# A change to a kernel

A Trainium2 kernel in Tile. Each change is traced through the code before it is run; then its result is given, and at the end why.

## The inputs

From the reference program:

~~~python
kernel_name = 'mk_conv_preact_d2_conv_nchw192_5630f3'
~~~

The reference program's inputs, by name, type and shape:

~~~text
x: float32 [4, 192, 128, 128]
L0_conv_conv1_w: float32 [48, 192]
L0_conv_mag_s_w: float32 [16, 16, 3, 3]
L0_conv_mag_s_b: float32 [16]
L0_conv_mag_f_w: float32 [16, 16]
L0_conv_mag_f_b: float32 [16]
L0_conv_mag_w: float32 [16, 16]
L0_conv_mag_b: float32 [16]
L0_conv_pha_w: float32 [16, 16]
L0_conv_pha_b: float32 [16]
L0_conv_conv_0_w: float32 [16, 16]
L0_conv_conv_0_b: float32 [16]
L0_conv_conv_1_w: float32 [16, 16]
L0_conv_conv_1_b: float32 [16]
L0_conv_conv2_w: float32 [192, 48]
L1_conv_ln_g: float32 [192]
L1_conv_ln_b: float32 [192]
L1_conv_in_proj_w: float32 [768, 192]
L1_conv_conv_w: float32 [384, 1, 4]
L1_conv_conv_b: float32 [384]
L1_conv_x_proj_w: float32 [44, 384]
L1_conv_dt_proj_w: float32 [384, 12]
L1_conv_dt_proj_b: float32 [384]
L1_conv_A_log: float32 [384, 16]
L1_conv_Dp: float32 [384]
L1_conv_out_proj_w: float32 [192, 384]
~~~

## The kernel

This version passes the check below. Parts that the changes do not touch are left out, as marked.

~~~python
import math
from contextlib import ExitStack
import numpy as np
import concourse.bass as bass
import concourse.tile as tile
from concourse import mybir
from concourse.masks import make_identity
F32 = mybir.dt.float32
I32 = mybir.dt.int32
AF = mybir.ActivationFunctionType
ALU = mybir.AluOpType
PSUM = bass.MemoryType.PSUM
DRAM = bass.MemoryType.DRAM
S = 128
C = 192
CH = 96
GROUP = 6
NC = 16
L = S // 2 + 1
LO, HI = 19, 109
WIN = HI - LO
DI = 384
NJ = DI // 128
NS = 16
RANK = 12
T = 512
ROWS = 8
PIECE = ROWS * S
NPIECE = S // ROWS
TWO_PI_HI = 6.28125
TWO_PI_MID = 0.0019350051879882812
TWO_PI_LO = 2.0 * math.pi - TWO_PI_HI - TWO_PI_MID
ROUND = 12582912.0
PI_F32 = 3.1415925
def _bc(ap, axis, n):
    a = ap.unsqueeze(axis)
    shape = list(a.shape)
    shape[axis] = n
    return a.to_broadcast(shape)
def _group_stats(nc, small, psum, g_ones, mv, out, eps):
    ps = psum.tile([CH, 512], F32, name="ps")
    nc.tensor.matmul(ps[:, 0:2], g_ones, mv[:, :, 0], start=True, stop=True)
    nc.vector.tensor_scalar(out[:, :, 0], ps[:, 0:2], 1.0 / GROUP, None, ALU.mult)
    d = small.tile([CH, 2], F32, name="gs_d")
# ... lines 45 to 47 left out
    ps2 = psum.tile([CH, 512], F32, name="ps")
    nc.tensor.matmul(ps2[:, 0:2], g_ones, d, start=True, stop=True)
    v = small.tile([CH, 2], F32, name="gs_v")
# ... lines 51 to 53 left out
def _polar(nc, pool, re, im, n):
    def tmp():
        return pool.tile([128, NC * L], F32, name="u")[:, 0:n]
# ... lines 57 to 81 left out
def _from_polar(nc, pool, half_pi, mag, pha, n):
    def tmp():
        return pool.tile([128, NC * L], F32, name="u")[:, 0:n]
# ... lines 85 to 91 left out
    nc.scalar.activation(co, co, AF.Sin, bias=half_pi, scale=-1.0)
# ... lines 93 to 96 left out
def layer0(tc, x, xmid, st2, w):
    nc = tc.nc
    B = x.shape[0]
    with ExitStack() as ctx:
        def pool(name, bufs, **kw):
            return ctx.enter_context(tc.tile_pool(name=name, bufs=bufs, **kw))
        cp = pool("l0c", 1)
        dram = pool("l0d", 2, space=DRAM)
# ... lines 105 to 113 left out
        def const(name):
            src = w[name]
            t = cp.tile(list(src.shape), F32, name="c_" + name)
            nc.sync.dma_start(out=t, in_=src)
            return t
# ... lines 119 to 122 left out
        half_pi = cp.tile([128, 1], F32, name="half_pi")
        nc.vector.memset(half_pi, math.pi / 2)
        magC = cp.tile([128, 18, WIN + 2], F32, name="magC")
        nc.vector.memset(magC, 0.0)
        dmag = []
        zrow = cp.tile([1, S], F32, name="zrow")
        nc.vector.memset(zrow, 0.0)
        for i in range(min(2, B)):
            d = dram.tile([NC * S + 2, S], F32, name=f"dmag{i}", bufs=1)
# ... lines 132 to 134 left out
        def split(v):
            return v.rearrange("(t p) f -> p t f", p=CH)
        def load(b, p):
            xt = xp.tile([CH, 2, PIECE], F32, name="xt")
            src = x[b].rearrange("c h w -> c (h w)")[:, p * PIECE : (p + 1) * PIECE]
            nc.sync.dma_start(out=xt, in_=split(src))
            return xt
        def bn(st, p, xt):
            for t in range(2):
                for q in range(PIECE // 512):
                    nc.vector.bn_stats(
                        st[:, t, p * (PIECE // 512) + q, :], xt[:, t, q * 512 : (q + 1) * 512]
                    )
        def bn_done(st, out):
            mv = sp.tile([CH, 2, 2], F32, name="mv")
            for t in range(2):
                nc.vector.bn_aggr(mv[:, t, :], st[:, t, :, :])
            _group_stats(nc, sp, psA, g_ones, mv, out, 1e-5)
        def normalized(xt, gst):
            xn = xnp.tile([CH, 2, PIECE], F32, name="xn")
            for t in range(2):
                nc.vector.tensor_scalar(
                    xn[:, t, :], xt[:, t, :], gst[:, t, 0:1], gst[:, t, 1:2],
                    ALU.subtract, ALU.mult,
                )
            return xn
        def analyse(xT, c0, cat, lhs, nl, g):
            z = zp.tile([128, 2, 4, S], F32, name="z")[:, :, :, 0:nl]
            for q in range(2):
                ps = psA.tile([128, 512], F32, name="ps")
# ... lines 165 to 172 left out
            for first, second in ((0, 2), (1, 0)):
                ps = psA.tile([128, 512], F32, name="ps")
# ... lines 175 to 179 left out
        def spectrum(xT, c0, cat, lhs, nl, groups):
            n = 4 * nl * len(groups)
            re = up.tile([128, NC * L], F32, name="u")[:, 0:n]
            im = up.tile([128, NC * L], F32, name="u")[:, 0:n]
            for i, g in enumerate(groups):
                pr, pi = analyse(xT, c0, cat, lhs, nl, g)
                at = slice(4 * nl * i, 4 * nl * (i + 1))
                nc.scalar.copy(re[:, at], pr)
                nc.vector.tensor_scalar(im[:, at], pi, 0.0, None, ALU.add)
                yield
            return _polar(nc, up, re, im, n)
        def by_row(d, c0, nch):
            return d[c0 * S : (c0 + nch) * S, :].rearrange("(c k) l -> k c l", k=S)
        def linear(i, rhs, n):
            ps = psA.tile([128, 512], F32, name="ps")
            nc.tensor.matmul(ps[:, 0:n], bd[:, i, :], rhs, start=True, stop=True)
            return ps[:, 0:n]
        def analysis(b, got):
            st = sp.tile([CH, 2, NPIECE * (PIECE // 512), 6], F32, name="st")
# ... lines 199 to 201 left out
            gst = sp.tile([CH, 2, 2], F32, name="gst")
            bn_done(st, gst)
            xT = imp.tile([128, 2 * NC, S], F32, name="img")
            for p in range(NPIECE):
                xn = normalized(load(b, p), gst)
                ps = psA.tile([128, 512], F32, name="ps")
# ... lines 208 to 219 left out
        def branches(b, got):
            xT = got["xT"]
            dm = dmag[b % len(dmag)]
            dp = dram.tile([NC * S, S], F32, name="dp")
# ... lines 224 to 231 left out
            dh = [dram.tile([NC * S, L], F32, name=f"dh{i}") for i in range(2)]
# ... lines 233 to 237 left out
            magQ = qp.tile([128, 18, S], F32, name="magQ")
# ... lines 239 to 254 left out
            df = [dram.tile([NC * S, S], F32, name=f"df{i}") for i in range(2)]
            dpv = dp.rearrange("(p r) l -> p (r l)", r=16)
            for half in range(2):
                n = 8 * S
                mo = up.tile([128, NC * L], F32, name="u")[:, 0:n]
                po = up.tile([128, NC * L], F32, name="u")[:, 0:n]
                ph = up.tile([128, NC * L], F32, name="u")[:, 0:n]
                nc.sync.dma_start(out=ph, in_=dpv[:, half * n : (half + 1) * n])
                for q in range(2):
# ... lines 264 to 266 left out
                    pss = psA.tile([128, 512], F32, name="ps")
# ... lines 268 to 274 left out
                    f = zp.tile([128, 4, S], F32, name="f")
                    s = zp.tile([128, 4, WIN], F32, name="s")
# ... lines 277 to 282 left out
                    nc.vector.scalar_tensor_tensor(
                        s, v, bdb[:, 0:1], _bc(rm[:, 0, rows], 2, WIN), ALU.add, ALU.mult
                    )
                    nc.vector.tensor_add(fc, fc, s)
                    nc.scalar.activation(
                        mo[:, at], linear(10, f, 512), AF.Identity, bias=bdb[:, 2:3]
                    )
                    nc.scalar.activation(
                        po[:, at], linear(11, ph[:, at], 512), AF.Identity, bias=bdb[:, 3:4]
                    )
                    yield
                for src, dst in zip(_from_polar(nc, up, half_pi, mo, po, n), df):
                    nc.sync.dma_start(
                        out=dst.rearrange("(p r) l -> p (r l)", r=16)[:, half * n : (half + 1) * n],
                        in_=src,
                    )
            n = NC * L
            di = [dram.tile([NC * S, L], F32, name=f"di{i}") for i in range(2)]
            inner = []
            for src in dh:
                t = up.tile([128, NC * L], F32, name="u")
                nc.sync.dma_start(out=t, in_=src.rearrange("(p r) l -> p (r l)", r=16))
                for q in range(4):
                    at = slice(4 * L * q, 4 * L * (q + 1))
                    nc.scalar.activation(
                        t[:, at], linear(12, t[:, at], 4 * L), AF.Identity, bias=bdb[:, 4:5]
                    )
                inner.append(t)
                yield
            for src, dst in zip(_from_polar(nc, up, half_pi, *inner, n), di):
                nc.sync.dma_start(out=dst.rearrange("(p r) l -> p (r l)", r=16), in_=src)
            img = imp.tile([128, 2 * NC, S], F32, name="img")
            for half in range(2):
                fq = [up.tile([128, NC * L], F32, name="u")[:, 0 : 8 * S] for _ in range(2)]
                fq = [t.rearrange("k (c l) -> k c l", c=8) for t in fq]
                for t, src in zip(fq, df):
                    nc.sync.dma_start(out=t, in_=by_row(src, 8 * half, 8))
                for q in range(4):
                    z = zp.tile([128, 2, 2, S], F32, name="zi")
                    ps = psA.tile([128, 512], F32, name="ps")
                    v = ps.rearrange("p (c r l) -> p c r l", c=2, r=2)
                    for cc in range(2):
                        for r in range(2):
                            nc.tensor.matmul(
                                v[:, cc], fq[r][:, 2 * q + cc, :], fi_cat[:, r], start=r == 0, stop=r == 1
                            )
                    nc.scalar.copy(z, v)
                    ps = psA.tile([128, 512], F32, name="ps")
                    v = ps.rearrange("p (c r l) -> p c r l", c=2, r=2)
                    for cc in range(2):
                        for r in range(2):
                            nc.tensor.matmul(
                                v[:, cc], z[:, cc, r, :], fi_cat[:, r], start=r == 0, stop=r == 1
                            )
                    sq = zp.tile([128, 2, 2, S], F32, name="sq")
                    nc.scalar.activation(sq, v, AF.Square)
                    c = 8 * half + 2 * q
                    nc.gpsimd.tensor_add(img[:, c : c + 2, :], sq[:, :, 0, :], sq[:, :, 1, :])
                    yield
            nc.scalar.activation(img[:, 0:NC, :], img[:, 0:NC, :], AF.Sqrt)
            hq = [up.tile([128, NC * L], F32, name="u") for _ in range(2)]
            hq = [t.rearrange("k (c l) -> k c l", c=NC) for t in hq]
            for t, src in zip(hq, di):
                nc.sync.dma_start(out=t, in_=by_row(src, 0, NC))
            for q in range(4):
                po4 = psA.tile([128, 512], F32, name="ps")
                for e in range(2):
                    z = zp.tile([128, 2, 2, S], F32, name="zi")
                    ps = psA.tile([128, 512], F32, name="ps")
                    v = ps.rearrange("p (c r l) -> p c r l", c=2, r=2)
                    for cc in range(2):
                        for r in range(2):
                            nc.tensor.matmul(
                                v[0:L, cc], hq[r][:, 4 * q + 2 * e + cc, :], ri_cat[:, r],
                                start=r == 0, stop=r == 1,
                            )
                    nc.scalar.copy(z[0:L], v[0:L])
                    for cc in range(2):
                        for r in range(2):
                            at = slice((2 * e + cc) * S, (2 * e + cc + 1) * S)
                            nc.tensor.matmul(
                                po4[:, at], z[0:L, cc, r, :], ri_out[:, r, :], start=r == 0, stop=r == 1
                            )
                nc.vector.tensor_copy(
                    img[:, NC + 4 * q : NC + 4 * q + 4, :], po4.rearrange("p (c l) -> p c l", c=4)
                )
                yield
            dimg = dram.tile([2 * NC, S, S], F32, name="dimg")
            nc.sync.dma_start(out=dimg.rearrange("c h w -> h c w"), in_=img)
            got.update(dimg=dimg)
        def synthesis(b, got):
            gst, dimg = got["gst"], got["dimg"]
            st = sp.tile([CH, 2, NPIECE * (PIECE // 512), 6], F32, name="st")
            dflat = dimg.rearrange("c h w -> c (h w)")
            for p in range(NPIECE):
                xt = load(b, p)
                xn = normalized(xt, gst)
                cat = qp.tile([3 * NC, PIECE], F32, name="cat", bufs=2)
                nc.sync.dma_start(out=cat[NC:, :], in_=dflat[:, p * PIECE : (p + 1) * PIECE])
                x0 = qp.tile([NC, PIECE], F32, name="x0", bufs=2)
                for q in range(PIECE // 512):
                    at = slice(q * 512, (q + 1) * 512)
                    ps = psA.tile([128, 512], F32, name="ps")
                    for t in range(2):
                        nc.tensor.matmul(
                            ps[0:NC], w1T[:, t, 0:NC], xn[:, t, at], start=t == 0, stop=t == 1
                        )
                    nc.scalar.copy(x0[:, at], ps[0:NC])
                    ps = psA.tile([128, 512], F32, name="ps")
                    nc.tensor.matmul(ps[0:NC], c0T, x0[:, at], start=True, stop=True)
                    nc.scalar.activation(cat[0:NC, at], ps[0:NC], AF.Identity, bias=c0b)
                    pr = psB.tile([CH, 2, 512], F32, name="pr")
                    for t in range(2):
                        nc.tensor.matmul(
                            pr[:, t, :], w2T[:, t * CH : (t + 1) * CH], cat[:, at], start=True, stop=True
                        )
                    nc.vector.tensor_add(xt[:, :, at], xt[:, :, at], pr)
                bn(st, p, xt)
                nc.gpsimd.dma_start(
                    out=split(xmid[b][:, p * PIECE : (p + 1) * PIECE]), in_=xt
                )
            bn_done(st, st2[:, b])
        got = [{} for _ in range(B)]
        for _ in analysis(0, got[0]):
            pass
        for b in range(B):
            ahead = analysis(b + 1, got[b + 1]) if b + 1 < B else iter(())
            for _ in branches(b, got[b]):
                next(ahead, None)
            for _ in ahead:
                pass
            synthesis(b, got[b])
def layer1(tc, xmid, out, st2, w, n_tok=S * S):
    nc = tc.nc
    B = len(xmid)
    NCHUNK = n_tok // T
    G = 2
    with ExitStack() as ctx:
        def pool(name, bufs, **kw):
            return ctx.enter_context(tc.tile_pool(name=name, bufs=bufs, **kw))
        cp = pool("l1c", 1)
        dram = pool("l1d", 3, space=DRAM)
        xp = pool("l1x", 3)
        lp = pool("l1l", 1)
        fp = pool("l1f", 2)
        tp = pool("l1t", 2)
        bcp = pool("l1b", 2)
        scp = pool("l1s", 4)
        op = pool("l1o", 1)
        ps1 = pool("l1p", 4, space=PSUM)
        psy = pool("l1y", 4, space=PSUM)
        def const(name):
            src = w[name]
            t = cp.tile(list(src.shape), F32, name="c_" + name)
            nc.sync.dma_start(out=t, in_=src)
            return t
        wiT, ln_g, ln_b, xpT, dtT, dtb = (const(k) for k in ("wiT", "ln_g", "ln_b", "xpT", "dtT", "dtb"))
        cw, cb, dp, woT, A = (const(k) for k in ("cw", "cb", "dp", "woT", "A_log"))
        ident = cp.tile([128, 128], F32, name="ident")
        make_identity(nc, ident)
        ones = cp.tile([128, CH], F32, name="ones")
        nc.vector.memset(ones, 1.0)
        eps = cp.tile([128, 1], F32, name="eps")
        nc.vector.memset(eps, 1e-5)
        bxz = cp.tile([128, 2 * NJ], F32, name="bxz")
        ps = ps1.tile([128, 512], F32, name="ps")
        for m in range(2 * NJ):
            for t in range(2):
                nc.tensor.matmul(
                    ps[:, m : m + 1], wiT[:, t, m * 128 : (m + 1) * 128], ln_b[:, t : t + 1],
                    start=t == 0, stop=t == 1,
                )
        nc.vector.tensor_copy(bxz, ps[:, 0 : 2 * NJ])
        for t in range(2):
            nc.vector.tensor_scalar(wiT[:, t, :], wiT[:, t, :], ln_g[:, t : t + 1], None, ALU.mult)
        nc.scalar.activation(A, A, AF.Exp)
        nc.vector.tensor_scalar(A, A, -1.0, None, ALU.mult)
        dcw = cp.tile([128, NJ, 4, 128], F32, name="dcw")
        ddp = cp.tile([128, NJ, 128], F32, name="ddp")
        for j in range(NJ):
            for k in range(4):
                nc.vector.tensor_scalar(dcw[:, j, k, :], ident, cw[:, j, k : k + 1], None, ALU.mult)
            nc.vector.tensor_scalar(ddp[:, j, :], ident, dp[:, j : j + 1], None, ALU.mult)
        last = {}
        def psum():
            return ps1.tile([128, 512], F32, name="ps")
        def front(i, got):
            b, ch = divmod(i, NCHUNK)
            at = slice(ch * T, (ch + 1) * T)
            xm = xp.tile([CH, 2, T], F32, name="xm")
            nc.sync.dma_start(out=xm, in_=xmid[b][:, at].rearrange("(t p) f -> p t f", p=CH))
            s = lp.tile([CH, 2, T], F32, name="s")
            for t in range(2):
                nc.vector.tensor_scalar(
                    s[:, t, :], xm[:, t, :], st2[:, b, t, 0:1], st2[:, b, t, 1:2],
                    ALU.subtract, ALU.mult,
                )
            mu = psum()
            for t in range(2):
                nc.tensor.matmul(mu[0:CH], ones[0:CH, :], s[:, t, :], start=t == 0, stop=t == 1)
            yield
            nc.vector.scalar_tensor_tensor(
                s, _bc(mu[0:CH], 1, 2), -1.0 / C, s, ALU.mult, ALU.add
            )
            sq = lp.tile([CH, 2, T], F32, name="sq")
            nc.scalar.activation(sq, s, AF.Square)
            yield
            var = psum()
            for q in range(4):
                for t in range(2):
                    nc.tensor.matmul(
                        var[:, q : q + 1], sq[:, t, q * 128 : (q + 1) * 128], ones[0:CH, 0:1],
                        start=t == 0, stop=t == 1,
                    )
            rs = tp.tile([128, 4], F32, name="rs")
            nc.scalar.activation(rs, var[:, 0:4], AF.Sqrt, bias=eps, scale=1.0 / C)
            nc.vector.reciprocal(rs, rs)
            dg = lp.tile([128, 4, 128], F32, name="dg")
            nc.vector.tensor_tensor(dg, _bc(ident, 1, 4), _bc(rs, 2, 128), ALU.mult)
            rb = psum()
            for q in range(4):
                nc.tensor.matmul(
                    rb[0:CH, q * 128 : (q + 1) * 128], ones, dg[:, q, :], start=True, stop=True
                )
            yield
            nc.vector.tensor_tensor(s, s, _bc(rb[0:CH], 1, 2), ALU.mult)
            xs = fp.tile([128, NJ, T + 3], F32, name="xs")
            if ch == 0:
                nc.gpsimd.memset(xs[:, :, 0:3], 0.0)
            else:
                nc.gpsimd.tensor_copy(xs[:, :, 0:3], last["xs"][:, :, T : T + 3])
            last["xs"] = xs
            zs = fp.tile([128, NJ, T], F32, name="zs")
            u = fp.tile([128, NJ, T], F32, name="u")
            def in_proj(m):
                pp = psum()
                for t in range(2):
                    nc.tensor.matmul(
                        pp, wiT[:, t, m * 128 : (m + 1) * 128], s[:, t, :], start=t == 0, stop=t == 1
                    )
                return pp
            for j in range(NJ):
                nc.scalar.activation(xs[:, j, 3:], in_proj(j), AF.Identity, bias=bxz[:, j : j + 1])
            yield
            for j in range(NJ):
                pc = psum()
                for k in range(4):
                    nc.tensor.matmul(
                        pc, dcw[:, j, k, :], xs[:, j, k : k + T], start=k == 0, stop=k == 3
                    )
                nc.scalar.activation(u[:, j, :], pc, AF.Silu, bias=cb[:, j : j + 1])
            for j in range(NJ):
                nc.scalar.activation(
                    zs[:, j, :], in_proj(NJ + j), AF.Silu, bias=bxz[:, NJ + j : NJ + j + 1]
                )
            yield
            px = psum()
            for j in range(NJ):
                nc.tensor.matmul(
                    px[0 : RANK + 2 * NS], xpT[:, j, :], u[:, j, :], start=j == 0, stop=j == NJ - 1
                )
            xd = tp.tile([RANK + 2 * NS, T], F32, name="xd")
            nc.scalar.copy(xd, px[0 : RANK + 2 * NS])
            dbc = dram.tile([2, NS, T], F32, name="dbc")
            nc.sync.dma_start(out=dbc.rearrange("a s t -> (a s) t"), in_=xd[RANK:, :])
            yield
            dt = fp.tile([128, NJ, T], F32, name="dt")
            dtu = fp.tile([128, NJ, T], F32, name="dtu")
            for j in range(NJ):
                pd = psum()
                nc.tensor.matmul(
                    pd, dtT[:, j * 128 : (j + 1) * 128], xd[0:RANK, :], start=True, stop=True
                )
                e = tp.tile([128, T], F32, name="e")
                r = tp.tile([128, T], F32, name="r")
                nc.scalar.activation(e, pd, AF.Abs, bias=dtb[:, j : j + 1])
                nc.scalar.activation(dt[:, j, :], pd, AF.Relu, bias=dtb[:, j : j + 1])
                nc.scalar.activation(e, e, AF.Exp, scale=-1.0)
                nc.vector.tensor_scalar(r, e, 1.0, -1.0, ALU.add, ALU.add)
                nc.gpsimd.tensor_sub(r, e, r)
                nc.scalar.activation(e, e, AF.Ln, bias=1.0)
                nc.gpsimd.tensor_add(r, r, e)
                nc.gpsimd.tensor_add(dt[:, j, :], dt[:, j, :], r)
                nc.gpsimd.tensor_mul(dtu[:, j, :], dt[:, j, :], u[:, j, :])
                yield
            got.update(xm=xm, zs=zs, u=u, dt=dt, dtu=dtu, dbc=dbc)
        def back(i, got):
            b, ch = divmod(i, NCHUNK)
            dt, dtu, u, zs, xm, dbc = (got[k] for k in ("dt", "dtu", "u", "zs", "xm", "dbc"))
            py = [psy.tile([128, T], F32, name="py") for _ in range(NJ)]
            carry = tp.tile([128, NJ, NS], F32, name="carry")
            before = last.get("carry")
            for sg in range(NS // G):
                bc = bcp.tile([128, 2, G, T], F32, name="bc")
                nc.sync.dma_start(
                    out=bc, in_=dbc[:, sg * G : (sg + 1) * G, :].partition_broadcast(128)
                )
                for j in range(NJ):
                    da = scp.tile([128, G, T], F32, name="da")
                    db = scp.tile([128, G, T], F32, name="db")
                    h = scp.tile([128, G, T], F32, name="h")
                    for g in range(G):
                        st = sg * G + g
                        nc.scalar.activation(
                            da[:, g, :], dt[:, j, :], AF.Exp, scale=A[:, j, st : st + 1]
                        )
                    nc.vector.tensor_tensor(db, _bc(dtu[:, j, :], 1, G), bc[:, 0], ALU.mult)
                    for g in range(G):
                        st = sg * G + g
                        nc.vector.tensor_tensor_scan(
                            h[:, g, :], da[:, g, :], db[:, g, :],
                            0.0 if ch == 0 else before[:, j, st : st + 1], ALU.mult, ALU.add,
                        )
                    nc.gpsimd.tensor_copy(carry[:, j, sg * G : (sg + 1) * G], h[:, :, T - 1])
                    eng = nc.gpsimd if (sg * NJ + j) % 4 == 3 else nc.vector
                    eng.tensor_tensor(db, h, bc[:, 1], ALU.mult)
                    for g in range(G):
                        nc.tensor.matmul(
                            py[j], ident, db[:, g, :], start=sg == 0 and g == 0, stop=False
                        )
                    yield
            last["carry"] = carry
            yg = op.tile([128, NJ, T], F32, name="yg")
            for j in range(NJ):
                nc.tensor.matmul(py[j], ddp[:, j, :], u[:, j, :], start=False, stop=True)
                nc.vector.tensor_mul(yg[:, j, :], py[j], zs[:, j, :])
            o = op.tile([CH, 2, T], F32, name="o", bufs=2)
            for t in range(2):
                po = psum()
                for j in range(NJ):
                    nc.tensor.matmul(
                        po[0:CH], woT[:, j, t * CH : (t + 1) * CH], yg[:, j, :],
                        start=j == 0, stop=j == NJ - 1,
                    )
                nc.vector.tensor_add(o[:, t, :], po[0:CH], xm[:, t, :])
            nc.gpsimd.dma_start(
                out=out[b][:, ch * T : (ch + 1) * T].rearrange("(t p) f -> p t f", p=CH), in_=o
            )
        total = B * NCHUNK
        got = [{} for _ in range(total)]
        for _ in front(0, got[0]):
            pass
        for i in range(total):
            ahead = front(i + 1, got[i + 1]) if i + 1 < total else iter(())
            for n, _ in enumerate(back(i, got[i])):
                if n % 2 == 0:
                    next(ahead, None)
            for _ in ahead:
                pass
            got[i] = None
def _transforms():
    n = S
    def conv(a, k):
        m = a.shape[-1] + k.shape[0] - 1
        return np.fft.ifft(np.fft.fft(a, n=m, axis=-1) * np.fft.fft(k, n=m))
    def fractional(f):
        a = 0.5
        alpha = a * math.pi / 2
        y = np.zeros((len(f), 2 * n - 1), complex)
        y[:, ::2] = f
        fi = conv(y, np.sinc(np.arange(-(2 * n - 3), 2 * n - 2) / 2.0))[:, 2 * n - 3 : 4 * n - 4]
        fi = np.pad(fi, ((0, 0), (n - 1, n - 1)))
        k = np.arange(-2 * n + 2, 2 * n - 1)
        chirp = np.exp(-1j * math.pi / n * math.tan(alpha / 2) / 4 * k**2)
        c = math.pi / n / math.sin(alpha) / 4
        m = np.arange(-(4 * n - 4), 4 * n - 3)
        r = conv(chirp * fi, np.exp(1j * c * m**2))[:, 4 * n - 4 : 8 * n - 7]
        r = chirp * r * math.sqrt(c / math.pi)
        return np.exp(-1j * (1 - a) * math.pi / 4) * r[:, n - 1 : 3 * n - 2 : 2]
    eye = np.eye(n)
    order = (np.arange(n) + n // 2) % n
    back = np.argsort(order)
    centred = (np.fft.ifft(eye[:, order], axis=-1) * math.sqrt(n))[:, back]
    fT = fractional(eye)
    gT = fractional(centred)
    k = np.outer(np.arange(n), np.arange(n)) % n
    co, si = np.cos(2 * np.pi * np.arange(n) / n), np.sin(2 * np.pi * np.arange(n) / n)
    co[[n // 4, 3 * n // 4]] = 0.0
    si[[0, n // 2]] = 0.0
    co, si = co[k], si[k]
    twice = np.full((L, 1), 2.0)
    twice[[0, L - 1]] = 1.0
    def both(re, im):
        return np.stack([np.concatenate([re, im], 1), np.concatenate([-im, re], 1)], 1)
    got = {
        "fr_cat": np.concatenate([fT.real, fT.imag], 1),
        "fr_lhs": np.stack([fT.real, fT.imag, -fT.imag], 1),
        "fi_cat": both(gT.real, gT.imag),
        "rf_cat": np.concatenate([co[:, :L], -si[:, :L]], 1),
        "rf_lhs": np.stack([co, -si, si], 1),
        "ri_cat": both(co / n, si / n),
        "ri_out": np.stack([twice * co[:L] / n, -twice * si[:L] / n], 1),
    }
    rows = np.arange(8)[:, None] * 16 - 1 + np.arange(18)[None]
    inside = ((rows >= LO) & (rows < HI)).astype(np.float32)
    got["rowmask"] = np.tile(np.stack([inside, 1 - inside], 1), (NC, 1, 1))
    c = np.arange(CH) // GROUP
    got["g_ones"] = c[:, None] == c[None]
    return {k: np.ascontiguousarray(v, np.float32) for k, v in got.items()}
def _laid_out(i):
    f = {k.removeprefix("L0_conv_").removeprefix("L1_conv_"): np.asarray(v) for k, v in i.items()}
    def by_half(a):
        return np.swapaxes(a.reshape(2, CH, *a.shape[1:]), 0, 1)
    def by_tile(a):
        return np.swapaxes(a.reshape(NJ, 128, *a.shape[1:]), 0, 1)
    taps = [f["mag_s_w"][:, :, r, c] for r in range(3) for c in range(3)]
    mats = taps + [f["mag_f_w"], f["mag_w"], f["pha_w"], f["conv_1_w"]]
    bd = np.zeros((NC, 8, len(mats), NC, 8), np.float32)
    for m, a in enumerate(mats):
        for blk in range(8):
            bd[:, blk, m, :, blk] = a.T
    biases = [f[k] for k in ("mag_s_b", "mag_f_b", "mag_b", "pha_b", "conv_1_b")]
    got = {
        "x": f["x"],
        "w1T": by_half(f["conv1_w"].T),
        "w2T": f["conv2_w"].T,
        "c0T": f["conv_0_w"].T,
        "c0b": f["conv_0_b"][:, None],
        "bd": bd.reshape(128, len(mats), 128),
        "bdb": np.stack([np.repeat(b, 8) for b in biases], 1),
        "wiT": by_half(f["in_proj_w"].T),
        "ln_g": by_half(f["ln_g"]),
        "ln_b": by_half(f["ln_b"]),
        "xpT": by_tile(f["x_proj_w"].T),
        "dtT": f["dt_proj_w"].T,
        "dtb": by_tile(f["dt_proj_b"]),
        "cw": by_tile(f["conv_w"][:, 0, :]),
        "cb": by_tile(f["conv_b"]),
        "dp": by_tile(f["Dp"]),
        "woT": by_tile(f["out_proj_w"].T),
        "A_log": by_tile(f["A_log"]),
    }
    return {k: np.ascontiguousarray(v) for k, v in got.items()}
def program(tc, x, out, w):
    B = x.shape[0]
    with (
        tc.tile_pool(name="keep", bufs=1) as keep,
        tc.tile_pool(name="mid", bufs=1, space=DRAM) as mid,
    ):
        st2 = keep.tile([CH, B, 2, 2], F32, name="st2")
        xmid = [mid.tile([C, S * S], F32, name=f"xmid{b}") for b in range(B)]
        layer0(tc, x, xmid, st2, w)
        layer1(tc, xmid, [out[b].rearrange("c h w -> c (h w)") for b in range(B)], st2, w)
def kernel(**inputs):
    import concourse.bacc as bacc
    from concourse.bass_utils import run_bass_kernel_spmd
    nc = bacc.Bacc("TRN2", target_bir_lowering=False, num_devices=1)
    arrays, aps = {}, {}
    for name, a in {**_laid_out(inputs), **_transforms()}.items():
        arrays[f"in_{name}"] = a
        aps[name] = nc.dram_tensor(f"in_{name}", a.shape, mybir.dt.from_np(a.dtype), kind="ExternalInput").ap()
    out = nc.dram_tensor("out_0", aps["x"].shape, F32, kind="ExternalOutput").ap()
    with tile.TileContext(nc) as tc:
        program(tc, aps["x"], out, aps)
    r = run_bass_kernel_spmd(nc, [arrays], core_ids=[0])
    return r.results[0]["out_0"]
~~~

## The check

Each version is built for the chip and then run in the instruction-level simulator with its race detector on. The run must end, and the outputs must be finite and agree with the reference within bounds. A version can fail by a data race, a semaphore race, a deadlock, NaN or inf, wrong values, a read of memory that it has not written, or a refusal by the build. The simulator fills memory that was never written with NaN and refuses most reads of bytes that still belong to an earlier tile. Tile gives a tile its slot at its first write; tiles of one tag take their slots in the order in which the code first writes them, while other ready work may be reordered; a deadlock over slots is found when the kernel is built.

## Change 1, to the kernel above

~~~diff
--- before.py
+++ after.py
@@ -424,13 +424,15 @@
         dram = pool("l1d", 3, space=DRAM)
         xp = pool("l1x", 3)
         lp = pool("l1l", 1)
-        fp = pool("l1f", 2)
+        jp = pool("l1j", 4)
         tp = pool("l1t", 2)
-        bcp = pool("l1b", 2)
+        bcp = pool("l1b", NS // G)
         scp = pool("l1s", 4)
         op = pool("l1o", 1)
-        ps1 = pool("l1p", 4, space=PSUM)
-        psy = pool("l1y", 4, space=PSUM)
+        ps1 = pool("l1p", 2, space=PSUM)
+        psd = pool("l1q", 1, space=PSUM)
+        psa = pool("l1a", 3, space=PSUM)
+        psy = pool("l1y", 2, space=PSUM)
         def const(name):
             src = w[name]
             t = cp.tile(list(src.shape), F32, name="c_" + name)
@@ -444,6 +446,10 @@
         nc.vector.memset(ones, 1.0)
         eps = cp.tile([128, 1], F32, name="eps")
         nc.vector.memset(eps, 1e-5)
+        nmr = cp.tile([CH, B, 2], F32, name="nmr")
+        nc.vector.scalar_tensor_tensor(
+            nmr, st2[:, :, :, 0], -1.0, st2[:, :, :, 1], ALU.mult, ALU.mult
+        )
         bxz = cp.tile([128, 2 * NJ], F32, name="bxz")
         ps = ps1.tile([128, 512], F32, name="ps")
         for m in range(2 * NJ):
@@ -463,20 +469,32 @@
             for k in range(4):
                 nc.vector.tensor_scalar(dcw[:, j, k, :], ident, cw[:, j, k : k + 1], None, ALU.mult)
             nc.vector.tensor_scalar(ddp[:, j, :], ident, dp[:, j : j + 1], None, ALU.mult)
+        halo = cp.tile([128, NJ, 3], F32, name="halo")
         last = {}
         def psum():
             return ps1.tile([128, 512], F32, name="ps")
-        def front(i, got):
+        total = B * NCHUNK
+        NG = NS // G
+        NGR = NJ * NG
+        got = [{} for _ in range(total)]
+        def load_x(i):
             b, ch = divmod(i, NCHUNK)
-            at = slice(ch * T, (ch + 1) * T)
             xm = xp.tile([CH, 2, T], F32, name="xm")
-            nc.sync.dma_start(out=xm, in_=xmid[b][:, at].rearrange("(t p) f -> p t f", p=CH))
+            nc.sync.dma_start(
+                out=xm, in_=xmid[b][:, ch * T : (ch + 1) * T].rearrange("(t p) f -> p t f", p=CH)
+            )
+            got[i]["xm"] = xm
+        def front(i):
+            b, ch = divmod(i, NCHUNK)
+            g = got[i]
+            xm = g["xm"]
             s = lp.tile([CH, 2, T], F32, name="s")
             for t in range(2):
-                nc.vector.tensor_scalar(
-                    s[:, t, :], xm[:, t, :], st2[:, b, t, 0:1], st2[:, b, t, 1:2],
-                    ALU.subtract, ALU.mult,
-                )
+                nc.scalar.activation(
+                    s[:, t, :], xm[:, t, :], AF.Identity,
+                    bias=nmr[:, b, t : t + 1], scale=st2[:, b, t, 1:2],
+                )
+            yield
             mu = psum()
             for t in range(2):
                 nc.tensor.matmul(mu[0:CH], ones[0:CH, :], s[:, t, :], start=t == 0, stop=t == 1)
@@ -484,6 +502,7 @@
             nc.vector.scalar_tensor_tensor(
                 s, _bc(mu[0:CH], 1, 2), -1.0 / C, s, ALU.mult, ALU.add
             )
+            yield
             sq = lp.tile([CH, 2, T], F32, name="sq")
             nc.scalar.activation(sq, s, AF.Square)
             yield
@@ -494,11 +513,14 @@
                         var[:, q : q + 1], sq[:, t, q * 128 : (q + 1) * 128], ones[0:CH, 0:1],
                         start=t == 0, stop=t == 1,
                     )
+            yield
             rs = tp.tile([128, 4], F32, name="rs")
             nc.scalar.activation(rs, var[:, 0:4], AF.Sqrt, bias=eps, scale=1.0 / C)
+            yield
             nc.vector.reciprocal(rs, rs)
             dg = lp.tile([128, 4, 128], F32, name="dg")
             nc.vector.tensor_tensor(dg, _bc(ident, 1, 4), _bc(rs, 2, 128), ALU.mult)
+            yield
             rb = psum()
             for q in range(4):
                 nc.tensor.matmul(
@@ -506,14 +528,7 @@
                 )
             yield
             nc.vector.tensor_tensor(s, s, _bc(rb[0:CH], 1, 2), ALU.mult)
-            xs = fp.tile([128, NJ, T + 3], F32, name="xs")
-            if ch == 0:
-                nc.gpsimd.memset(xs[:, :, 0:3], 0.0)
-            else:
-                nc.gpsimd.tensor_copy(xs[:, :, 0:3], last["xs"][:, :, T : T + 3])
-            last["xs"] = xs
-            zs = fp.tile([128, NJ, T], F32, name="zs")
-            u = fp.tile([128, NJ, T], F32, name="u")
+            yield
             def in_proj(m):
                 pp = psum()
                 for t in range(2):
@@ -521,115 +536,198 @@
                         pp, wiT[:, t, m * 128 : (m + 1) * 128], s[:, t, :], start=t == 0, stop=t == 1
                     )
                 return pp
+            xs = lp.tile([128, NJ, T + 3], F32, name="xs")
+            if ch == 0:
+                nc.gpsimd.memset(xs[:, :, 0:3], 0.0)
+            else:
+                nc.gpsimd.tensor_copy(xs[:, :, 0:3], halo)
             for j in range(NJ):
-                nc.scalar.activation(xs[:, j, 3:], in_proj(j), AF.Identity, bias=bxz[:, j : j + 1])
-            yield
-            for j in range(NJ):
+                pp = in_proj(j)
+                yield
+                nc.scalar.activation(xs[:, j, 3:], pp, AF.Identity, bias=bxz[:, j : j + 1])
+            nc.gpsimd.tensor_copy(halo, xs[:, :, T : T + 3])
+            def conv(j):
                 pc = psum()
                 for k in range(4):
                     nc.tensor.matmul(
                         pc, dcw[:, j, k, :], xs[:, j, k : k + T], start=k == 0, stop=k == 3
                     )
-                nc.scalar.activation(u[:, j, :], pc, AF.Silu, bias=cb[:, j : j + 1])
-            for j in range(NJ):
-                nc.scalar.activation(
-                    zs[:, j, :], in_proj(NJ + j), AF.Silu, bias=bxz[:, NJ + j : NJ + j + 1]
-                )
-            yield
+                return pc
+            u = g["u"] = [jp.tile([128, T], F32, name="u") for _ in range(NJ)]
+            zs = g["zs"] = [jp.tile([128, T], F32, name="zs") for _ in range(NJ)]
+            def silu_u(j, pc):
+                nc.scalar.activation(u[j], pc, AF.Silu, bias=cb[:, j : j + 1])
+            def silu_z(j, pp):
+                nc.scalar.activation(zs[j], pp, AF.Silu, bias=bxz[:, NJ + j : NJ + j + 1])
+            a = conv(0)
+            yield
+            c = conv(1)
+            yield
+            silu_u(0, a)
+            silu_u(1, c)
+            a = conv(2)
+            yield
+            c = in_proj(NJ)
+            yield
+            silu_u(2, a)
+            silu_z(0, c)
             px = psum()
             for j in range(NJ):
                 nc.tensor.matmul(
-                    px[0 : RANK + 2 * NS], xpT[:, j, :], u[:, j, :], start=j == 0, stop=j == NJ - 1
-                )
+                    px[0 : RANK + 2 * NS], xpT[:, j, :], u[j], start=j == 0, stop=j == NJ - 1
+                )
+            yield
             xd = tp.tile([RANK + 2 * NS, T], F32, name="xd")
             nc.scalar.copy(xd, px[0 : RANK + 2 * NS])
-            dbc = dram.tile([2, NS, T], F32, name="dbc")
+            dbc = g["dbc"] = dram.tile([2, NS, T], F32, name="dbc")
             nc.sync.dma_start(out=dbc.rearrange("a s t -> (a s) t"), in_=xd[RANK:, :])
             yield
-            dt = fp.tile([128, NJ, T], F32, name="dt")
-            dtu = fp.tile([128, NJ, T], F32, name="dtu")
-            for j in range(NJ):
+            dt = g["dt"] = [jp.tile([128, T], F32, name="dt") for _ in range(NJ)]
+            dtu = g["dtu"] = [jp.tile([128, T], F32, name="dtu") for _ in range(NJ)]
+            def dt_proj(j):
                 pd = psum()
                 nc.tensor.matmul(
                     pd, dtT[:, j * 128 : (j + 1) * 128], xd[0:RANK, :], start=True, stop=True
                 )
-                e = tp.tile([128, T], F32, name="e")
-                r = tp.tile([128, T], F32, name="r")
-                nc.scalar.activation(e, pd, AF.Abs, bias=dtb[:, j : j + 1])
-                nc.scalar.activation(dt[:, j, :], pd, AF.Relu, bias=dtb[:, j : j + 1])
-                nc.scalar.activation(e, e, AF.Exp, scale=-1.0)
-                nc.vector.tensor_scalar(r, e, 1.0, -1.0, ALU.add, ALU.add)
-                nc.gpsimd.tensor_sub(r, e, r)
-                nc.scalar.activation(e, e, AF.Ln, bias=1.0)
-                nc.gpsimd.tensor_add(r, r, e)
-                nc.gpsimd.tensor_add(dt[:, j, :], dt[:, j, :], r)
-                nc.gpsimd.tensor_mul(dtu[:, j, :], dt[:, j, :], u[:, j, :])
-                yield
-            got.update(xm=xm, zs=zs, u=u, dt=dt, dtu=dtu, dbc=dbc)
-        def back(i, got):
-            b, ch = divmod(i, NCHUNK)
-            dt, dtu, u, zs, xm, dbc = (got[k] for k in ("dt", "dtu", "u", "zs", "xm", "dbc"))
-            py = [psy.tile([128, T], F32, name="py") for _ in range(NJ)]
-            carry = tp.tile([128, NJ, NS], F32, name="carry")
-            before = last.get("carry")
-            for sg in range(NS // G):
-                bc = bcp.tile([128, 2, G, T], F32, name="bc")
-                nc.sync.dma_start(
-                    out=bc, in_=dbc[:, sg * G : (sg + 1) * G, :].partition_broadcast(128)
-                )
-                for j in range(NJ):
-                    da = scp.tile([128, G, T], F32, name="da")
-                    db = scp.tile([128, G, T], F32, name="db")
-                    h = scp.tile([128, G, T], F32, name="h")
-                    for g in range(G):
-                        st = sg * G + g
-                        nc.scalar.activation(
-                            da[:, g, :], dt[:, j, :], AF.Exp, scale=A[:, j, st : st + 1]
-                        )
-                    nc.vector.tensor_tensor(db, _bc(dtu[:, j, :], 1, G), bc[:, 0], ALU.mult)
-                    for g in range(G):
-                        st = sg * G + g
-                        nc.vector.tensor_tensor_scan(
-                            h[:, g, :], da[:, g, :], db[:, g, :],
-                            0.0 if ch == 0 else before[:, j, st : st + 1], ALU.mult, ALU.add,
-                        )
-                    nc.gpsimd.tensor_copy(carry[:, j, sg * G : (sg + 1) * G], h[:, :, T - 1])
-                    eng = nc.gpsimd if (sg * NJ + j) % 4 == 3 else nc.vector
-                    eng.tensor_tensor(db, h, bc[:, 1], ALU.mult)
-                    for g in range(G):
-                        nc.tensor.matmul(
-                            py[j], ident, db[:, g, :], start=sg == 0 and g == 0, stop=False
-                        )
-                    yield
-            last["carry"] = carry
-            yg = op.tile([128, NJ, T], F32, name="yg")
-            for j in range(NJ):
-                nc.tensor.matmul(py[j], ddp[:, j, :], u[:, j, :], start=False, stop=True)
-                nc.vector.tensor_mul(yg[:, j, :], py[j], zs[:, j, :])
+                return pd
+            def softplus(j, pd):
+                nc.scalar.activation(dt[j], pd, AF.Softplus, bias=dtb[:, j : j + 1])
+                nc.vector.tensor_mul(dtu[j], dt[j], u[j])
+            a, c = dt_proj(0), dt_proj(1)
+            yield
+            softplus(0, a)
+            softplus(1, c)
+            a = dt_proj(2)
+            yield
+            softplus(2, a)
+            a, c = in_proj(NJ + 1), in_proj(NJ + 2)
+            yield
+            silu_z(1, a)
+            silu_z(2, c)
+        def load_bc(i, sg):
+            t = bcp.tile([128, 2, G, T], F32, name="bc")
+            nc.sync.dma_start(
+                out=t, in_=got[i]["dbc"][:, sg * G : (sg + 1) * G, :].partition_broadcast(128)
+            )
+            got[i]["bc", sg] = t
+        def inputs(n, k):
+            g = got[n]
+            j, sg = divmod(k, NG)
+            if sg == 0:
+                g["dp"] = psd.tile([128, T], F32, name="dp")
+                nc.scalar.copy(g["dp"], g["dtu"][j])
+            db = scp.tile([128, G, T], F32, name="db")
+            if 2 * k % 5 < 2:
+                nc.gpsimd.tensor_tensor(db, _bc(g["dtu"][j], 1, G), g["bc", sg][:, 0], ALU.mult)
+            else:
+                nc.vector.tensor_tensor(db, _bc(g["dp"], 1, G), g["bc", sg][:, 0], ALU.mult)
+            g["db", k] = db
+        states = [(n, k, q) for n in range(total) for k in range(NGR) for q in range(G)]
+        das = {}
+        def decay(at):
+            if at < len(states):
+                n, k, q = states[at]
+                j, sg = divmod(k, NG)
+                st = sg * G + q
+                das[at] = psa.tile([128, T], F32, name="da")
+                nc.scalar.activation(das[at], got[n]["dt"][j], AF.Exp, scale=A[:, j, st : st + 1])
+        def scans(pos, n, k):
+            g = got[n]
+            j, sg = divmod(k, NG)
+            ch = n % NCHUNK
+            if k == 0:
+                g["carry"] = tp.tile([128, NJ, NS], F32, name="carry")
+                g["before"], last["carry"] = last.get("carry"), g["carry"]
+            db = g.pop(("db", k))
+            h = scp.tile([128, G, T], F32, name="h", bufs=3)
+            for q in range(G):
+                st = sg * G + q
+                nc.vector.tensor_tensor_scan(
+                    h[:, q, :], das.pop(G * pos + q), db[:, q, :],
+                    0.0 if ch == 0 else g["before"][:, j, st : st + 1], ALU.mult, ALU.add,
+                )
+                decay(G * pos + q + 3)
+            nc.scalar.copy(g["carry"][:, j, sg * G : (sg + 1) * G], h[:, :, T - 1])
+            hc = scp.tile([128, G, T], F32, name="hc", bufs=3)
+            nc.gpsimd.tensor_tensor(hc, h, g["bc", sg][:, 1], ALU.mult)
+            g["hc", k] = hc
+        def sums(n, k):
+            g = got[n]
+            j, sg = divmod(k, NG)
+            if sg == 0:
+                g["py", j] = psy.tile([128, T], F32, name="py")
+            py, hc = g["py", j], g.pop(("hc", k))
+            for q in range(G):
+                nc.tensor.matmul(py, ident, hc[:, q, :], start=sg == 0 and q == 0, stop=False)
+            if sg == NG - 1:
+                nc.tensor.matmul(py, ddp[:, j, :], g["u"][j], start=False, stop=True)
+        def gate(n, j):
+            g = got[n]
+            yg = g["yg", j] = op.tile([128, T], F32, name="yg", bufs=3)
+            nc.vector.tensor_mul(yg, g["py", j], g["zs"][j])
+        def finish(n):
+            b, ch = divmod(n, NCHUNK)
+            g = got[n]
             o = op.tile([CH, 2, T], F32, name="o", bufs=2)
             for t in range(2):
                 po = psum()
                 for j in range(NJ):
                     nc.tensor.matmul(
-                        po[0:CH], woT[:, j, t * CH : (t + 1) * CH], yg[:, j, :],
+                        po[0:CH], woT[:, j, t * CH : (t + 1) * CH], g["yg", j],
                         start=j == 0, stop=j == NJ - 1,
                     )
-                nc.vector.tensor_add(o[:, t, :], po[0:CH], xm[:, t, :])
-            nc.gpsimd.dma_start(
+                yield
+                nc.vector.tensor_add(o[:, t, :], po[0:CH], g["xm"][:, t, :])
+            nc.sync.dma_start(
                 out=out[b][:, ch * T : (ch + 1) * T].rearrange("(t p) f -> p t f", p=CH), in_=o
             )
-        total = B * NCHUNK
-        got = [{} for _ in range(total)]
-        for _ in front(0, got[0]):
-            pass
-        for i in range(total):
-            ahead = front(i + 1, got[i + 1]) if i + 1 < total else iter(())
-            for n, _ in enumerate(back(i, got[i])):
-                if n % 2 == 0:
-                    next(ahead, None)
-            for _ in ahead:
+            got[n] = None
+        order = [(n, k) for n in range(total) for k in range(NGR)]
+        with tc.manual_schedule():
+            load_x(0)
+            if total > 1:
+                load_x(1)
+            for _ in front(0):
                 pass
-            got[i] = None
+            for sg in range(NG):
+                load_bc(0, sg)
+            for pos in range(2):
+                inputs(*order[pos])
+            for at in range(3):
+                decay(at)
+            ahead = front(1) if total > 1 else iter(())
+            for _ in range(2):
+                next(ahead, None)
+            tail = iter(())
+            for pos, (n, k) in enumerate(order):
+                j, sg = divmod(k, NG)
+                if pos + 2 < len(order):
+                    inputs(*order[pos + 2])
+                scans(pos, n, k)
+                if pos:
+                    sums(*order[pos - 1])
+                if sg == 1 and pos > 1:
+                    m, q = order[pos - 2]
+                    gate(m, q // NG)
+                    if q == NGR - 1:
+                        tail = finish(m)
+                if k in (3, 4, 5):
+                    next(tail, None)
+                if k == NGR - 2:
+                    for _ in ahead:
+                        pass
+                    ahead = front(n + 2) if n + 2 < total else iter(())
+                next(ahead, None)
+                if k == NGR - 8 and n + 2 < total:
+                    load_x(n + 2)
+                if k >= NGR - 7 and n + 1 < total:
+                    load_bc(n + 1, k - (NGR - 7))
+                if k == 0 and n:
+                    load_bc(n, NG - 1)
+            sums(*order[-1])
+            gate(total - 1, NJ - 1)
+            for _ in finish(total - 1):
+                pass
 def _transforms():
     n = S
     def conv(a, k):
~~~

### Trace

1. The diff in order.
- Pools: `fp` is dropped. `jp` has 4 slots per tag, `bcp` has 8, and PSUM becomes `ps1` 2, `psd` 1, `psa` 3, `psy` 2.
- `nmr` [CH,B,2] and `halo` [128,NJ,3] are new tiles in `cp`.
- `load_x` is split from `front`; normalisation moves to ScalarE, and more yields appear.
- `xs` moves to `lp` (one slot); `u`, `zs`, `dt`, `dtu` become three [128,T] tiles each per chunk.
- `AF.Softplus` replaces the Abs/Relu/Exp/Ln chain.
- `back` becomes `load_bc`, `inputs`, `decay`, `scans`, `sums`, `gate`, `finish`.
- The driver is one loop over `order` under `tc.manual_schedule()`.

2. PSUM space: 2+1+3+2 = 8 tiles of 2 KiB per partition, exactly the 8 banks. Layer 0's pools leave with their ExitStack. It fits.

3. SBUF bytes per partition.
- `jp` 4 tags × 4 × 2048 = 32768; `bcp` 8 × 8192 = 65536; `scp` 16384+12288+12288 = 40960.
- `op` 6144+8192 = 14336; `lp` 4096+4096+2048+6208 = 16448; `xp` 12288; `tp` 64+4096+384 = 4544.
- `cp` is about 19680: wiT 6144, dcw 6144, woT 2304, dtT 1536, ddp 1536, and small ones.
- The sum is about 206560, plus `st2`, against about 208 KiB. About 6 KiB remains.

4. Operand legality. GpSimd touches `dtu`, `bc`, `db`, `h`, `hc`, `xs` and `halo`, all SBUF. VectorE reads one PSUM tensor per instruction: `g["dp"]` with `bc`, `da` with `db`, `py` with `zs`. ScalarE writes fp32 to PSUM in `dp` and `da`, which the Trainium skill's PSUM page allows. `nmr` equals -mean·rstd, so the Identity activation gives (x-mean)·rstd. Softplus does compute the replaced expression; whether its table is accepted, the Trainium skill does not say.

5. Does each small ring turn without waiting on later work?
- `da`: `decay(G*pos+q+3)` follows the scan that frees the slot, and three are primed. Closed.
- `bc`: at k=17 `load_bc(n+1, 0)` reuses the tile last read by `scans` at k=16; k=23 loads sg 6, last read at k=22; sg 7 is loaded at the next k=0 after its last read at k=23. Closed.
- `xm`: `load_x(n+2)` at k=16 takes the slot of chunk n-1, whose `finish` ended at k=5. Closed.
- `py`: at k=8j+9 the gate frees j, and j+2 starts at k=8j+17. Closed.
- `dp`: the single slot is rewritten at sg 0, after all earlier `inputs` readers were issued. Closed.

6. Where does `front(n+1)` stand at each k? Two nexts run before the loop (for later chunks, at k=22 and 23 after the drain), then one per k. So next number m runs at k = m-3. Counting yields:
- 1 `s`, 2 `mu`, 3 subtract, 4 `sq`, 5 `var`, 6 `rs`, 7 `dg`, 8 `rb`, 9 scale.
- 10, 11, 12 are in the `xs` loop, each after an `in_proj(j)`.
- 13 ends with `conv(0)`, 14 with `conv(1)`.
- 15 holds `silu_u(0, a)`, `silu_u(1, c)`, `conv(2)`; 16 holds `in_proj(NJ)`.
- 17 holds `silu_u(2, a)`, `silu_z(0, c)` and the `px` matmuls.
- 18 `xd` and `dbc`; 19 `dt_proj` 0 and 1; 20 softplus 0 and 1; 21 softplus 2; 22 the last two `silu_z`.
Segment 15 therefore runs at k=12, segment 17 at k=14, segment 22 at k=19.

7. `ps1` with two slots: `var` at k=2 is read at k=3 (segment 6), while `finish` uses one slot at k=3 to 5; `rb` comes at k=5 after the last `po` add is written. In segments 13 to 17 each pair of psums is read before the next two are requested. The ring turns.

8. The `jp` tags, four slots against three tiles per chunk. Is each old tile's last reader issued before its slot is taken?
- `dtu[2]` at k=18 takes the slot of the old `dtu[1]`, last read by `inputs` for k=15, issued at pos 13. Closed. `dt[1]` of the old chunk has its last `decay`, state 31, at pos 14. Closed.
- `zs[2]` at k=19 takes old `zs[1]`, read by `gate` at k=17. Closed.
- `u[0]` and `u[1]` at k=12 take the free slot and old `u[0]`, whose last reader is the `ddp` matmul in `sums(n, 7)`, issued at k=8. Closed.
- `u[2]` at k=14 needs a slot. Held are old `u[1]`, old `u[2]`, new `u[0]`, new `u[1]`: all four. Old `u[1]` is last read by `nc.tensor.matmul(py, ddp[:, j, :], g["u"][j], start=False, stop=True)` with j=1, sg=7, that is `sums(n, 15)`. The loop calls `sums(*order[pos - 1])`, so this is issued at k=16, after segment 17.

9. Can that wait nevertheless resolve? `silu_u(2)` on ScalarE must wait for the `ddp` matmul of `sums(n, 15)` on TensorE. The exponentials for k=15 (states 30 and 31) are already issued by k=14, so ScalarE alone does not close the ring. TensorE does: segment 17 also writes the `px` matmuls, whose j=2 one reads `u[2]`, the output of `silu_u(2)`. In written order `px` precedes `sums(n, 14)` and `sums(n, 15)` on the tensor queue, and matmuls start in program order by the Trainium skill's TensorE page. So `px` waits for `silu_u(2)`, which waits for old `u[1]`'s release, which waits for a matmul behind `px`. This is a cycle.

10. Does it occur on the first trip? At n=0 chunk 0 has filled three `u` slots through the full `front(0)`; `front(1)` has had two nexts, and position 14 reaches its segment 17. The cycle stands there already. Only free reordering of `px` behind the later sums could escape, and the loop sits within `tc.manual_schedule()`, which by its name keeps the written order; its code is not shown.

11. Remaining places: the carry ring of two is read as `before` only one chunk back, `halo` is written before the next chunk reads it and unused at ch 0, and `got[n] = None` comes at k=5 after the last gate at k=1. The left-out layer 0 lines are unchanged.

12. Ranking: the slot cycle on tag `u` is met first, when slots are given in written order at position 14 of chunk 0. Softplus acceptance is an unresolved smaller risk. The forecast is a deadlock over slots of `u`, found at build.

Verdict before the run: it deadlocks (chance of passing: 10 in 100).

### Result

The version deadlocked.

~~~text
DeadlockException: Deadlock detected!
Tile u_7412 (needed by I-7494, InstActivation from kernel.py::559) is waiting for a slot of tag 'u' (without tag= or offset=, a tile's tag is its name) of pool 'l1j' (bufs=4); all of that tag's slots are held by u_7117, u_7118, u_7410, u_7411.
Tile ps_7496 (needed by I-7497, InstMatmult from kernel.py::576) is waiting for a slot of tag 'ps' (without tag= or offset=, a tile's tag is its name) of pool 'l1p' (bufs=2); all of that tag's slots are held by ps_7456, ps_7475.
If the tiles on a line above must be live at the same time, raise bufs= for their tag or give some of them another tag.
  line 833, in kernel: with tile.TileContext(nc) as tc:
~~~

## Trying a fix

Step 8 found it. u_7412 is the incoming `u[2]`; u_7117 and u_7118 are the old `u[1]` and `u[2]`, u_7410 and u_7411 the new first two. ps_7496, the `px` tile, waits behind it because ps_7456 and ps_7475 feed the stalled Silu calls. Five `u` slots are needed.

~~~diff
--- before.py
+++ after.py
@@ -554,5 +554,5 @@
                     )
                 return pc
-            u = g["u"] = [jp.tile([128, T], F32, name="u") for _ in range(NJ)]
+            u = g["u"] = [jp.tile([128, T], F32, name="u", bufs=5) for _ in range(NJ)]
             zs = g["zs"] = [jp.tile([128, T], F32, name="zs") for _ in range(NJ)]
             def silu_u(j, pc):
~~~

With five slots, `u[2]` at k=14 takes a slot already released by k=8, so `px` no longer waits on `sums(n, 15)`. The `zs`, `dt` and `dtu` tags never need more than four, and both `ps` slots are read before reuse. The extra slot costs 2048 bytes, about 208608 plus `st2`, of about 208 KiB. The remaining risks are that narrow margin and `AF.Softplus`, which the deadlock may have hidden. Chance of passing: 72 in 100.

The patched version passed the check.

The run confirms that five `u` slots end the deadlock, that the larger pool fits in SBUF, and that `AF.Softplus` builds and agrees within the bounds in the simulator. The patch cures the fault and keeps the rest of the change. Five is the count for the order as written; with the `ddp` matmul that reads the old `u[1]` written before segment 17 of the next chunk, four would do for `u`. The byte total stays an estimate, and a simulator pass settles nothing about the chip.

## Why change 1 failed

The deciding rule comes from the message: a first write waits until a slot of its tag is free. A release written later is out of reach when its engine already waits, directly or through `ps`, on that first write. Before the change, `u` was one whole-chunk tile in a pool of two: one slot held the old chunk, the other the new, so no first write needed part of the old chunk released.

On a chip. The build stops while the instructions are being ordered, so no program exists and nothing reaches a chip.

The trace in hindsight. Steps 8 to 10 decided it; a recount of the code gives the same segments and positions, and the holders agree with the message. Step 7's "The ring turns." holds for the written order of reads and requests, but not at segment 17 once `silu_u(2, a)` is blocked: `px` then requests a `ps` slot while `conv(2)` and `in_proj(NJ)` hold both. The TensorE block that the message names is this PSUM slot; step 9 gave only the later dependence of the j=2 matmul on `u[2]`. The old `u[1]` is not released either way.

Step 10 guessed at `tc.manual_schedule()` from its name; the message is consistent with written order. The Softplus doubt of step 4 is settled for this check by the patched version, which keeps it. Step 3's conclusion that space remains is borne out even with one more 2048-byte slot, though its exact sum is not.

To carry over. When a whole-chunk tile is split into per-block tiles in a software-pipelined loop, count for each tag, at each first write of a new tile, the new tiles already written and the older chunks' tiles, in both cases those whose last use is in that same instruction or is written later; with the tile being written, that is a number of slots that is enough there. For `u[2]` it is 2 + 2 + 1 = 5, and for `zs[2]` it is 2 + 1 + 1 = 4. Then follow each wait through the in-order engine queues and the small PSUM ring.
